# A change to a kernel

A Trainium2 kernel in raw Bass. Each change is traced through the code before it is run; then its result is given, and at the end why.

## The inputs

From the reference program:

~~~python
kernel_name = 'mk_vit_tower_cls_d1_tok_img2048_r4_cd61d4'
~~~

The reference program's inputs, by name, type and shape:

~~~text
x: float32 [16, 256, 64, 2]
cls_tok: float32 [1, 1, 512]
L0_tok_log_dt: float32 [256]
L0_tok_B_ri: float32 [256, 64, 2]
L0_tok_inv_A_real: float32 [256, 64]
L0_tok_A_imag: float32 [256, 64]
L0_attn_gamma: float32 [512]
L0_attn_beta: float32 [512]
L0_attn_W_in: float32 [512, 384]
L0_attn_b_in: float32 [384]
L0_attn_W_out: float32 [128, 512]
L0_attn_b_out: float32 [512]
L0_attn_W_skip: float32 [512, 512]
L0_attn_b_skip: float32 [512]
L0_ffn_gate_w: float32 [512, 8]
L0_ffn_w_gate: float32 [8, 512, 352]
L0_ffn_w_up: float32 [8, 512, 352]
L0_ffn_w_down: float32 [8, 352, 512]
L0_ffn_sw_gate: float32 [512, 704]
L0_ffn_sw_up: float32 [512, 704]
L0_ffn_sw_down: float32 [704, 512]
~~~

## The kernel

This version passes the check below. Parts that the changes do not touch are left out, as marked.

~~~python
import concourse.bass as bass
from concourse import mybir
from contextlib import ExitStack
F32 = mybir.dt.float32
F16 = mybir.dt.float16
I32 = mybir.dt.int32
ALU = mybir.AluOpType
ACT = mybir.ActivationFunctionType
AX = mybir.AxisListType
P = 128
B, T, N, D = 16, 256, 64, 512
S = 128
E, H = 8, 352
HS = 2 * H
EPS = 1e-5
KD = D // P
J = T // 2
NB = 8
NA = D // NB
TC = 16
JC = TC // 2
NCH = T // TC
TOK = B * TC
TILES = 1 + 2 * NCH
SHM = 5
SHT = HS - SHM * P
KH = (H + P - 1) // P
HK = [min(P, H - i * P) for i in range(KH)]
SW, SX, SY = 64.0, 256.0, 4.0
SXW = 1.0 / (SX * SW)
CAP = ((B * T + 1 + P - 1) // P + 1) * P
NSLOT = (2 * (B * T + 1) + E * (P - 1)) // P + 1
NSLOT += NSLOT % 2
ZERO = E * CAP
ZT = NSLOT - 2 * (B * T + 1) // P
DUMP = ZERO + ZT * P
NR = DUMP + 2 * P
UG = (KD // 2) * 2 * 2 * H
# ... lines 39 to 43 left out
def at_least(eng, sem, value):
    if isinstance(value, int) and value <= 0:
        return
    eng.wait_ge(sem, value)
def apart(eng, sem):
    eng.sem_inc(sem, 1)
# ... lines 50 to 52 left out
    def take(self, shape, dt):
        n = (1 if dt == F16 else 2)
        for d in shape[1:]:
            n *= d
        v = self.ap[:, self.at:self.at + n]
        self.at += n
        if dt != F16:
            v = v.bitcast(dt)
        names = "abcde"[:len(shape) - 1]
        if len(names) > 1:
            v = v.rearrange("p (" + " ".join(names) + ") -> p " + " ".join(names), **dict(zip(names, shape[1:])))
        return v
class Chain:
    def __init__(self, eng, sem):
        self.eng, self.sem, self.n = eng, sem, 0
        self.loop = None
    def value(self):
        if self.loop is None:
# ... lines 71 to 73 left out
    def do(self, ins):
        ins.then_inc(self.sem, 1)
        self.n += 1
    def sync(self):
        self.eng.wait_ge(self.sem, self.value())
    def link(self, ins):
        self.do(ins)
        self.sync()
# ... lines 82 to 88 left out
def vit_tower(nc, x, cls_tok, log_dt, b_ri, inv_a_real, a_imag, gamma, beta, w_in, b_in, w_out, b_out,
              w_skip, b_skip, gate_w, w_gate, w_up, w_down, sw_gate, sw_up, sw_down, out):
    top = ExitStack()
    def sem(name):
        return top.enter_context(nc.semaphore(name))
    def sb_in(stack):
        return lambda name, shape, dt: stack.enter_context(nc.sbuf_tensor(name, shape, dt))
    hs_d = nc.dram_tensor("h_tok", [NCH, TOK, D], F32).ap()
    xs_d = nc.dram_tensor("x_slots", [NR, XW], F16).ap()
    rs_d = nc.dram_tensor("sums", [(TILES + 1 + ZT) * P, D], F32).ap()
    w16_d = nc.dram_tensor("w_halves", [2 * E, P, UW], F16).ap()
    with top:
        keep = sb_in(top)
        psum = [top.enter_context(nc.psum_tensor(f"bank{i}", [P, D], F32)) for i in range(8)]
        tok = keep("tok", [P, TILES], I32)
        run = keep("run", [P, E], F32)
        ident16 = keep("ident16", [P, P], F16)
        pcol = keep("pcol", [P, 1], F32)
        zrow = keep("zrow", [P, XW], F16)
        rev = keep("rev", [P, 2, E], F32)
        tbl = keep("tbl", [P, 5, NSLOT], I32)
        jn = keep("jn", [P, NSLOT], F32)
        jp = keep("jp", [P, NSLOT], F32)
        jf = keep("jf", [P, TILES], F32)
        ecap = keep("ecap", [P, E], F32)
        one8 = keep("one8", [P, E], F32)
# ... lines 115 to 120 left out
        wsgu = high.take([P, KD, 2, 2 * HS], F16)
        wsd = high.take([P, SHM + 1, 2, D], F16)
        win = high.take([P, KD, 2, 3 * S], F16)
        wskip = high.take([P, KD, 2, D], F16)
        wout = high.take([P, 2, D], F16)
        late = Region(high.ap[:, high.at:])
        x2T = high.take([P, 2, KD, TOK], F16)
        x3T = high.take([P, 2, KD, TOK], F16)
        gT = high.take([P, SHM + 1, 2, TOK], F16)
        xf = high.take([P, 2, D], F32)
        gw = sb("gw", [P, KD, 2, E], F16)
        brow = sb("brow", [33, D], F16)
        ones_row = sb("ones_row", [33, P], F16)
        tri = sb("tri", [P, P], F16)
        ones16 = sb("ones16", [P, P], F16)
        cb = sb("cb", [P, 3], F32)
        cbh = sb("cbh", [P, 1], F32)
        mask0 = sb("mask0", [P, 1], F32)
        dump_s = sb("dump_s", [P, 2], F32)
        cT = low.take([P, 2, J, B], F32)
        pet = low.take([P, 2, J, NB], F32)
        pg = low.take([P, 2, NB, J], F32)
        ph = low.take([P, 2, NB, J], F32)
        early = Region(low.ap[:, low.at:])
        et = low.take([P, 4, JC, NA], F32)
        pp = low.take([P, 2, JC, NB, B], F32)
        pt = low.take([P, 2, JC, NB, B], F32)
        ea = low.take([P, 2, JC, NA], F32)
        with ExitStack() as ph0:
# ... lines 150 to 165 stand in the diff
            bet = t0("bet", [P, KD], F32)
# ... lines 167 to 174 stand in the diff
            io2 = t0("io2", [P, NSLOT], I32)
# ... lines 176 to 186 stand in the diff
            p_ct = sem("p_ct")
            p_tp = sem("p_tp")
            p_te = sem("p_te")
# ... lines 190 to 196 stand in the diff
            jobs = [("win", rows(w_in), 3 * S)]
            jobs += [("wskip", rows(w_skip), D)]
            jobs += [("wout", w_out.rearrange("(k p) n -> p k n", p=P), D)]
            jobs += [("gw", rows(gate_w), E)]
            for kind, w in (("g", sw_gate), ("u", sw_up)):
                r = rows(w)
                jobs += [(kind + "0", r[:, :, 0:SHM * P // 2], SHM * P // 2), (kind + "1", r[:, :, SHM * P // 2:SHM * P], SHM * P // 2),
                         (kind + "t", r[:, :, SHM * P:HS], SHT)]
            jobs += [("d0", sw_down[0:4 * P, :].rearrange("(k p) n -> p k n", p=P), D)]
            jobs += [("d1", sw_down[4 * P:5 * P, :].rearrange("(k p) n -> p k n", p=P), D)]
            jobs += [("d2", sw_down[5 * P:HS, :].rearrange("(k p) n -> p k n", k=1), D)]
            def half(kind, h):
                if kind == "win":
                    return win[:, :, h, :]
                if kind == "wskip":
                    return wskip[:, :, h, :]
                if kind == "wout":
                    return wout[:, h:h + 1, :]
                if kind == "gw":
                    return gw[:, :, h, :]
                if kind == "d0":
                    return wsd[:, 0:4, h, :]
                if kind == "d1":
                    return wsd[:, 4:5, h, :]
                if kind == "d2":
                    return wsd[SHT:2 * SHT, 5:6, h, :]
                c0 = 0 if kind[0] == "g" else SHM * P
                if kind[1] == "t":
                    c0, n = 2 * SHM * P + (0 if kind[0] == "g" else SHT), SHT
                else:
                    n = SHM * P // 2
                    c0 += int(kind[1]) * n
                return wsgu[:, :, h, c0:c0 + n]
            def staged(i):
# ... lines 231 to 239 stand in the diff
                sp.dma_start(dtj[:], log_dt.rearrange("(j t) -> j t", t=2)).then_inc(p_in, 16)
                sp.dma_start(aj[:, 0, :], inv_a_real.rearrange("(j t) n -> j (t n)", t=2)).then_inc(p_in, 16)
                sp.dma_start(aj[:, 1, :], a_imag.rearrange("(j t) n -> j (t n)", t=2)).then_inc(p_in, 16)
                sp.dma_start(bj[:], b_ri.rearrange("(j t) n r -> j (t n) r", t=2)).then_inc(p_in, 16)
                sp.dma_start(gam[:], gamma.rearrange("(k p) -> p k", p=P), allow_slow_non_contiguous=True).then_inc(p_in, 16)
                sp.dma_start(bet[:], beta.rearrange("(k p) -> p k", p=P), allow_slow_non_contiguous=True).then_inc(p_in, 16)
                sp.dma_start(bin_[:], b_in.rearrange("(k p) -> p k", p=P), allow_slow_non_contiguous=True).then_inc(p_in, 16)
                sp.dma_start(bo[:, 0, :], b_out.rearrange("(a n) -> a n", a=1)).then_inc(p_in, 16)
                sp.dma_start(bo[:, 1, :], b_skip.rearrange("(a n) -> a n", a=1)).then_inc(p_in, 16)
# ... lines 249 to 259 stand in the diff
                    sp.dma_start(none[:, z, :], zrow[:].bitcast(I32)).then_inc(p_z, 16)
                sp.wait_ge(p_z, 16 * ZT)
                for z in range(ZT):
                    sp.dma_start(none[:, z, D + E:D + E + 1], zt[:, z:z + 1], allow_slow_non_contiguous=True).then_inc(p_z, 16)
                sp.wait_ge(p_z, 32 * ZT)
            @block.gpsimd
            def _(gp):
                nc.gpsimd.memset(ident16[:], 0.0).then_inc(p_gp, 1)
                nc.gpsimd.memset(identf[:], 0.0).then_inc(p_gp, 1)
                nc.gpsimd.memset(tri[:], 1.0).then_inc(p_gp, 1)
                nc.gpsimd.memset(ones16[:], 1.0).then_inc(p_gp, 1)
                nc.gpsimd.memset(zrow[:], 0.0).then_inc(p_gp, 1)
                nc.gpsimd.memset(ones_row[:], 1.0).then_inc(p_gp, 1)
                gp.wait_ge(p_gp, 6)
                for m in (ident16, identf):
                    nc.gpsimd.affine_select(out=m[:], in_=m[:], compare_op=ALU.not_equal, fill=1.0, base=0,
                                            pattern=[[-1, P]], channel_multiplier=1).then_inc(p_gp, 1)
                nc.gpsimd.affine_select(out=tri[:], in_=tri[:], compare_op=ALU.is_gt, fill=0.0, base=0,
                                        pattern=[[1, P]], channel_multiplier=-1).then_inc(p_gp, 1)
                nc.gpsimd.iota(io[:], pattern=[[0, 2], [1, E]], base=0, channel_multiplier=0).then_inc(p_gp, 1)
                nc.gpsimd.iota(pi[:], pattern=[[0, 1]], base=0, channel_multiplier=1).then_inc(p_gp, 1)
                nc.gpsimd.iota(tok[:], pattern=[[P, TILES]], base=0, channel_multiplier=1).then_inc(p_gp, 1)
                nc.gpsimd.iota(zrow[:, 2 * D + 16:2 * D + 18].bitcast(I32), pattern=[[0, 1]], base=TILES * P, channel_multiplier=1).then_inc(p_gp, 1)
# ... lines 283 to 334 stand in the diff
                    nc.scalar.activation(pet[:, r].rearrange("p j n -> p n j"), pe_[:, r], ACT.Copy)
# ... lines 336 to 368 stand in the diff
                dtb = pw_[:, 0, 0:2].rearrange("p (t o) -> p t o", o=1).broadcast_to([P, 2, N])
                two = lambda ap: ap.rearrange("p (t n) -> p t n", t=2)
                link(TT(two(w(2)), two(w(1)), dtb, ALU.mult))
                link(TS(w(2), w(2), -0.5, None, ALU.mult))
                link(TT(two(w(3)), two(aj[:, 1, :]), dtb, ALU.mult))
                link(TS(w(3), w(3), 0.5, None, ALU.mult))
                link(TS(w(4), w(2), -1.0, 1.0, ALU.mult, ALU.add))
                link(TT(w(5), w(4), w(4), ALU.mult))
                link(TT(w(6), w(3), w(3), ALU.mult))
                link(TT(w(7), w(5), w(6), ALU.add))
                link(nc.vector.reciprocal(w(8), w(7)))
                link(TS(w(9), w(2), 1.0, None, ALU.add))
                link(TT(w(10), w(9), w(4), ALU.mult))
# ... lines 382 to 388 stand in the diff
                link(TT(w(13), bi, w(3), ALU.mult))
                link(TT(w(12), w(12), w(13), ALU.subtract))
                link(TT(w(14), br, w(3), ALU.mult))
                link(TT(w(15), bi, w(4), ALU.mult))
                link(TT(w(14), w(14), w(15), ALU.add))
                link(TT(two(w(16)), two(w(8)), dtb, ALU.mult))
# ... lines 395 to 439 stand in the diff
                        w = b[:, r:r + 1].rearrange("p r (o j) -> p r o j", o=1).broadcast_to([P, 2, n, J])
# ... lines 441 to 459 stand in the diff
        hc = mixed.take([P, 2, D], F32)
        sg = gated.take([P, H], F32)
        gx = gated.take([P, H], F32)
        gh = gated.take([P, 2, H], F16)
        gT2 = [gated.take([P, 2, KH, P], F16) for b in range(2)]
        x2w = Region(sb("x2w", [P, 4 * D], F16)[:])
        results = Region(x2w.ap)
        x2r = x2w.take([P, 2, 2, D], F16)
        yo = [results.take([P, D], F32) for b in range(2)]
        x3w = sb("x3w", [P, 2, XW], F16)
        x3r = x3w[:, :, 0:2 * D].rearrange("p i (h d) -> p i h d", h=2)
        x3e = x3w[:, :, 2 * D:2 * D + 32].bitcast(F32)
        x3t = x3w[:, :, 2 * D:2 * D + 32].bitcast(I32)
        h2 = sb("h2", [P, 2, D], F32)
        r_o = sb("r_o", [P, 2, D], F32)
        stat = sb("stat", [P, 2, 2, 6], F32)
        mv = sb("mv", [P, 2, 2, 2], F32)
        sc = sb("sc", [P, 8, 2], F32)
        pwc = sb("pwc", [P, 2, 2], F32)
        ir = sb("ir", [P, 2], F32)
        gates = Region(sb("gates", [P, 10 * TOK], F16)[:])
# ... lines 481 to 489 left out
        carry = sb("carry", [P, B], F32)
        fix = sb("fix", [P, B], F32)
# ... lines 492 to 512 left out
        HK2 = KD // 2
# ... lines 514 to 519 left out
        xT = [slots_in.take([P, 2, KD, P], F16) for b in range(UNROLL)]
        ext = [slots_in.take([P, 16], F32) for b in range(UNROLL)]
        BX = [psum[0], psum[3]]
        BU = [psum[1], psum[2]]
        BD, BS, BY, BG, BB = psum[3], psum[4], psum[5], psum[6], psum[7]
# ... lines 525 to 579 left out
        def iterate(eng, body, chain=None, per=None):
# ... lines 581 to 583 left out
            with eng.Fori(LOOP0, LOOP1) as k:
                if chain is not None:
                    chain.enter(k, LOOP0, per)
                body(k)
            if chain is not None:
# ... lines 589 to 594 left out
        GB, UB, TB, DB = psum[1], psum[2], psum[6], psum[5]
# ... lines 596 to 633 left out
        with nc.Block() as block:
            @block.sync
            def _(sp):
# ... lines 637 to 639 left out
                def load_unit(u):
                    for g, w in enumerate((w_g, w_u)):
                        sp.dma_start(rgu[:, g], one(w, u).rearrange("u p k n -> (u p) k n")).then_inc(c_wi, 16)
                    e, c = u // 2, u % 2 * (D // 2)
                    src = w_down[bass.ds(e, 1), :, bass.ds(c, D // 2)].rearrange("e h d -> (e h) d")
                    sp.dma_start(rdn[:, 0:2, :], src[0:2 * P].rearrange("(k p) d -> p k d", p=P)).then_inc(c_wi, 16)
                    sp.dma_start(rdn[0:HK[2], 2, :], src[2 * P:H]).then_inc(c_wi, 16)
                def store_unit(u):
                    dst = one(w16_d, u).rearrange("u p n -> (u p) n")
                    sp.dma_start(dst[:, 0:UG], hgu[:].rearrange("p k h n -> p (k h n)")).then_inc(c_wo, 16)
                    sp.dma_start(dst[:, UG:UW], hdn[:].rearrange("p k h n -> p (k h n)")).then_inc(c_wo, 16)
# ... lines 651 to 654 left out
                def body(k):
                    if htok(k + 1):
# ... lines 657 to 660 left out
                        src = hs_d[bass.ds(n - 1, 1)].rearrange("q (i p) d -> p (q i) d", p=P)
                        sp.dma_start(hx[:], src).then_inc(c_hx, 16)
                    elif k + 1 == 0:
                        sp.dma_start(hx[:, 0, :], cls_tok.rearrange("a b d -> (a b) d").broadcast_to([P, D])).then_inc(c_hx, 16)
# ... lines 665 to 669 left out
                    if isinstance(k, int) and k == NCH:
                        sp.wait_ge(c_ri, 1)
                        for e in range(E):
                            row = sp.value_load(runi[0:1, e:e + 1], min_val=0, max_val=ZERO - 3 * P)
                            sp.dma_start(xs_d[bass.ds(row, 3 * P), :].bitcast(I32).rearrange("(i p) w -> p i w", p=P),
                                         zrow[:].bitcast(I32).rearrange("p (o w) -> p o w", o=1).broadcast_to([P, 3, XW // 2])).then_inc(c_z, 16)
# ... lines 676 to 681 left out
                    if has(k - 1):
# ... lines 683 to 685 left out
                        dst = rs_d[bass.ds(r0 * P, tiles(n) * P)].rearrange("(i p) d -> p i d", p=P)
                        sp.dma_start(dst, r_o[:, 0:tiles(n), :]).then_inc(c_ro, 16)
                    if htok(k + 2):
                        n = k + 2
                        sp.wait_ge(c_toke, n * 2)
                        dst = hs_d[bass.ds(n - 1, 1)].rearrange("q (c t) (b a) -> b (q c) t a", t=TC, a=NA)
                        for b in range(NB):
                            sp.dma_start(dst[b], hst[b * B:(b + 1) * B].rearrange("c j t a -> c (j t) a")).then_inc(c_hst, 16)
# ... lines 694 to 708 left out
                sp.dma_start(out[:, 0, :], rs_d[0:1, :].broadcast_to([B, D])).then_inc(d_cl, 16)
# ... lines 710 to 714 left out
            def _(gp):
                ch = Chain(gp, c_p)
                gp.wait_ge(c_cst, 1)
                def link(ins):
                    ch.link(ins)
                    apart(gp, c_sep)
                TT, TS = nc.gpsimd.tensor_tensor, nc.gpsimd.tensor_scalar
# ... lines 722 to 725 left out
                def body(k):
                    if has(k + 1):
                        n = k + 1
                        gp.wait_ge(c_st2, n + 1)
                        at_least(gp, c_xf2, n)
                        at_least(gp, c_prom, n)
                        apart(gp, c_sep)
# ... lines 733 to 742 left out
                    if has(k - 1):
                        n = k - 1
                        at_least(gp, c_sca, n * 64)
                        link(nc.gpsimd.tensor_copy(x3t[:, 0:tiles(n), E], tok[:, bass.ds(rows_of(n), tiles(n))]))
                        gp.wait_ge(c_sl, n + 1)
                        gp.wait_ge(c_hi3, n * 2 + 2)
                        gp.wait_ge(c_lo3, n * 2 + 2)
                        if isinstance(k, int) and k == LAST:
                            gp.wait_ge(c_z, 16 * E)
                        apart(gp, c_sep)
# ... lines 753 to 758 left out
                    if has(k):
                        n, nt = k, tiles(k)
                        for i in range(nt):
                            gp.wait_ge(c_st3, n * 2 + (i + 1) * 2 // nt)
                            at_least(gp, c_xf3, n * 2)
                            apart(gp, c_sep)
# ... lines 765 to 767 left out
                    if htok(k):
                        gp.wait_ge(c_wh, k)
                        for g in range(2):
                            TT(hgu[:, :, 1, g * H:(g + 1) * H], rgu[:, g], hgu[:, :, 0, g * H:(g + 1) * H], ALU.subtract)
                        TT(hdn[:, 0:2, 1, :], rdn[:, 0:2, :], hdn[:, 0:2, 0, :], ALU.subtract)
                        TT(hdn[0:HK[2], 2, 1, :], rdn[0:HK[2], 2, :], hdn[0:HK[2], 2, 0, :], ALU.subtract).then_inc(c_wl, 1)
                iterate(gp, body, ch, PER_POOL)
                gp.wait_ge(c_sca, 64 * (NCH + 1))
                gp.wait_ge(c_ro, 16 * (NCH + 1))
                gp.wait_ge(d_t2, 1)
                apart(gp, d_seg)
                def powers(i, b):
                    gp.wait_ge(d_ld, i + 1)
                    at_least(gp, d_wv, i - 1)
                    nc.gpsimd.tensor_tensor(ex[:, b % 2, 0, :], base[:], ld[:, b % 2, :], ALU.pow).then_inc(d_ex, 1)
                def add_rows(i, b):
                    gp.wait_ge(d_ye, i + 1)
                    apart(gp, d_seg)
                    for h in range(2):
                        if isinstance(i, int) and i < 3:
                            at_least(gp, d_ys[h], (i + 1 - h) // 2 * 16)
                        else:
                            done = gp.value_load(tbl[0:1, 2 + h, bass.ds(i, 1)], min_val=16, max_val=8 * NSLOT)
                            gp.wait_ge(d_ys[h], done)
                        apart(gp, d_seg)
# ... lines 793 to 798 left out
                over_tiles(gp, combine)
# ... lines 800 to 802 left out
            def _(pe):
                MM = nc.tensor.matmul
                def split3(dst, stat_of, mov_of, steps):
                    last = None
                    parts = [(0, 0), (0, 1), (1, 0)]
                    for s_, step in enumerate(steps):
                        for a, b in parts:
                            last = MM(dst, stat_of(step, a), mov_of(step, b),
                                      start=(s_ == 0 and a + b == 0), stop=(s_ == len(steps) - 1 and a == 1))
                    return last
                def transposes(bank, rows):
                    for h in range(2):
                        for c in range(KD):
                            last = nc.tensor.transpose(bank[:].bitcast(F16)[:, (h * KD + c) * P:(h * KD + c + 1) * P],
                                                       rows[:, h, c * P:(c + 1) * P], ident16[:])
                    return last
                def features(k):
# ... lines 820 to 823 left out
                    for j in range(JC):
                        for f in range(2):
                            for t in range(2):
                                q = slice(t * N, (t + 1) * N)
                                last = MM(BU[t][:, j * NA:(j + 1) * NA], pp[q, f, j].rearrange("p b c -> p (b c)"),
                                          ea[q, f, j, :], start=(f == 0), stop=(f == 1))
                                if j == JC - 1 and f == 1:
                                    last.then_inc(c_tokm, 1)
# ... lines 832 to 840 left out
                def body(k):
                    if has(k - 1):
# ... lines 843 to 845 left out
                        for m in range(SHM + 1):
                            at_least(pe, c_gm, n * 6 + m - 1)
                            bank = BU[m % 2]
                            if m < SHM:
                                for g in range(2):
                                    c0 = g * SHM * P + m * P
                                    last = split3(bank[:, g * TOK:g * TOK + w], lambda s_, a: wsgu[:, s_, a, c0:c0 + P],
                                                  lambda s_, b: x3T[:, b, s_, 0:w], range(KD))
                            else:
                                last = split3(bank[:, 0:w], lambda s_, a: wsgu[:, s_, a, 2 * SHM * P:2 * HS],
                                              lambda s_, b: x3T[:, b, s_, 0:w], range(KD))
                            last.then_inc(c_up, 1)
# ... lines 858 to 862 left out
                    def project(i):
# ... lines 864 to 869 left out
                        t = slice(i * P, (i + 1) * P)
# ... lines 871 to 874 left out
                        MM(BY[:], ones_row[:], brow[:], start=False, stop=True).then_inc(c_out, 2 // tiles(n))
                    def shared_down(i):
# ... lines 877 to 885 left out
                        last = MM(BD[:], gT[SHT:P, SHM, 0, t], wsd[SHT:P, SHM, 1, :], start=False, stop=True)
                        last.then_inc(c_dn, 2 // tiles(n))
# ... lines 888 to 891 left out
                    if has(k + 1):
# ... lines 893 to 897 left out
                        for q in range(tiles(n)):
                            transposes((psum[0], BG)[q], x2r[:, q]).then_inc(c_t2, 2 // tiles(n))
# ... lines 900 to 907 left out
                    for m in range(3):
                        if has(k + 1):
# ... lines 910 to 912 left out
                            dst = (BG[:, 0:w], BB[:, 0:w], BG[:, TOK:TOK + w])[m]
                            last = split3(dst, lambda s_, a: win[:, s_, a, m * S:(m + 1) * S],
                                          lambda s_, b: x2T[:, b, s_, 0:w], range(KD))
                            if m == 2:
                                last.then_inc(c_gt, 1)
                        if m == 1 and has(k) and tiles(k) == 2:
                            rows3(k, 1)
                    if has(k):
                        n = k
                        pe.wait_ge(c_e3, (n + 1) * 2)
                        for i in range(tiles(n)):
                            t = slice(i * P, (i + 1) * P)
                            last = split3(BS[:, i * E:(i + 1) * E], lambda s_, a: x3T[:, a, s_, t],
                                          lambda s_, b: gw[:, s_, b, :], range(KD))
                        last.then_inc(c_rt, 1)
# ... lines 928 to 930 left out
                def gate_up(i, b, unit):
                    pe.wait_ge(d_xl[b], xcount(i, b))
                    at_least(pe, d_gf, i)
                    for c in range(KD):
                        for a, w in ((0, 0), (0, 1), (1, 0)):
# ... lines 936 to 938 left out
                            last = MM(UB[:, 0:H], xT[b][:, a, c, :], wexp[:, u, o + H:o + 2 * H], start=s_, stop=e_)
                    last.then_inc(d_gu, 1)
                def down(i, b, unit):
                    pe.wait_ge(d_ge, i + 1)
                    at_least(pe, d_ye, i)
                    for c in range(KH):
                        for a, w in ((0, 0), (0, 1), (1, 0)):
                            o = UG + (c * 2 + w) * (D // 2)
                            last = MM(DB[:], gT2[b % 2][0:HK[c], a, c, :], wexp[0:HK[c], bass.ds(unit, 2), o:o + D // 2],
                                      start=(c == 0 and a + w == 0), stop=(c == KH - 1 and a == 1))
                    last.then_inc(d_dn, 1)
                def prod_T(i):
# ... lines 951 to 953 left out
                    for h in range(2):
                        for c in range(KH):
                            last = nc.tensor.transpose(T16[0:HK[c], (h * KH + c) * P:(h * KH + c + 1) * P],
                                                       gh[:, h, c * P:c * P + HK[c]], ident16[:])
                    last.then_inc(d_gt, 1)
# ... lines 959 to 981 left out
            def _(act):
                A = nc.scalar.activation
                def rows_hi(n, i):
# ... lines 985 to 988 left out
                    A(x3r[:, i, 0, :], xf[:, i, :], ACT.Copy).then_inc(c_hi3, 2 // nt)
                def tok_out(n, half):
                    act.wait_ge(c_tokm, n * 2 - 1 + half)
                    A(hst[:, :, half, :], BU[half][:].rearrange("p (j a) -> p j a", a=NA), ACT.Copy).then_inc(c_toke, 1)
                def silu(n, m):
# ... lines 994 to 997 left out
                    A(sgs[P - p1:P, m % 2, 0:w], BU[m % 2][0:p1, 0:w], ACT.Silu, scale=SXW).then_inc(c_sg, 1)
                def ghigh(n, m):
# ... lines 1000 to 1002 left out
                    A(gT[p0:P, m, 0, 0:w], gf[p0:P, m % 2, 0:w], ACT.Copy).then_inc(c_gh, 1)
                def body(k):
                    if has(k - 1):
                        silu(k - 1, 0)
                    if has(k):
# ... lines 1008 to 1010 left out
                        A(yT[:, 0, 0:w], hsc[:, 0:w], ACT.Copy).then_inc(c_yh, 1)
                    if has(k - 1):
                        silu(k - 1, 1)
                    if has(k):
# ... lines 1015 to 1018 left out
                        A(ir[:], sc[:, 4, :], ACT.Copy).then_inc(c_irc, 1)
                        A(hc[:, 0:nt, :], hx[:, 0:nt, :], ACT.Copy).then_inc(c_prom, 1)
# ... lines 1021 to 1027 left out
                    if has(k + 1):
# ... lines 1029 to 1031 left out
                        A(x2r[:, 0:nt, 0, :], xf[:, 0:nt, :], ACT.Copy).then_inc(c_hi2, 1)
                    if has(k):
                        rows_hi(k, 0)
                    if has(k + 1):
                        n, nt = k + 1, tiles(k + 1)
                        at_least(act, c_out, (k + 1) * 2)
                        for i in range(nt):
                            act.wait_ge(c_t2, n * 2 + (i + 1) * 2 // nt)
                            A(x2T[:, :, :, i * P:(i + 1) * P].rearrange("p h k t -> p (h k) t"),
                              (psum[0], BG)[i][:].bitcast(F16).rearrange("p (c t) -> p c t", t=P), ACT.Copy).then_inc(c_e2, 2 // nt)
                    def rows_t(i):
                        nt = tiles(k)
                        act.wait_ge(c_t3, k * 2 + (i + 1) * 2 // nt)
                        A(x3T[:, :, :, i * P:(i + 1) * P].rearrange("p h k t -> p (h k) t"),
                          BX[i][:].bitcast(F16).rearrange("p (c t) -> p c t", t=P), ACT.Copy).then_inc(c_e3, 2 // nt)
# ... lines 1047 to 1054 left out
                    if htok(k):
# ... lines 1056 to 1059 left out
                        A(rdn[0:HK[2], 2, :], rdn[0:HK[2], 2, :], ACT.Copy, scale=SW).then_inc(c_ws, 1)
                    if has(k) and tiles(k) == 2:
                        rows_t(1)
                    if has(k + 1):
# ... lines 1064 to 1067 left out
                        A(tc[:, 0:w], BG[:, TOK:TOK + w], ACT.Tanh, bias=cb[:, 2:3], scale=SXW).then_inc(c_th, 1)
# ... lines 1069 to 1072 left out
                    if htok(k):
# ... lines 1074 to 1077 left out
                        A(hdn[0:HK[2], 2, 0, :], rdn[0:HK[2], 2, :], ACT.Copy).then_inc(c_wh, 1)
                act.wait_ge(c_cst, 2)
                iterate(act, body)
                def expert(i, b):
                    act.wait_ge(d_gu, i + 1)
                    A(sg[:], GB[:, 0:H], ACT.Silu, scale=SXW).then_inc(d_sg, 1)
                    act.wait_ge(d_gf, i + 1)
                    at_least(act, d_gt, i)
                    A(gh[:, 0, :], gx[:], ACT.Copy).then_inc(d_gh, 1)
                over_tiles(act, expert)
            @block.vector
            def _(v):
                ch = Chain(v, c_v)
                link = ch.link
                TT, TS, STT = nc.vector.tensor_tensor, nc.vector.tensor_scalar, nc.vector.scalar_tensor_tensor
                RED = nc.vector.tensor_reduce
                def tok_e(n, part):
# ... lines 1095 to 1099 left out
                    if part < 4:
                        ins = TT(o(et[:, part]), gq((0, 1, 0, 1)[part]), er((0, 1, 1, 0)[part]), ALU.mult)
# ... lines 1102 to 1109 left out
                def tok_p(n, f):
# ... lines 1111 to 1121 left out
                    else:
                        fl = lambda t: t[:, f - 4].rearrange("p j b c -> p (j b c)")
                        ins = TT(fl(pp), fl(pp), fl(pt), ALU.subtract if f == 4 else ALU.add)
                        if f == 5:
                            ch.sync()
                            ins.then_inc(c_tokp, 1)
                        else:
                            ch.do(ins)
                def glow(n, m):
# ... lines 1131 to 1133 left out
                    TT(low, gf[p0:P, m % 2, 0:w], gT[p0:P, m, 0, 0:w], ALU.subtract).then_inc(c_gl, 1)
                def gprod(n, m):
# ... lines 1136 to 1139 left out
                    STT(gf[p0:P, m % 2, 0:w], u, SXW, sgs[p0:P, m % 2, 0:w], ALU.mult, ALU.mult).then_inc(c_gm, 1)
# ... lines 1141 to 1177 left out
                def scan(n):
# ... lines 1179 to 1195 left out
                    STT(hsc[:, 0:w], al[:, 0:w], SY, tc[:, 0:w], ALU.mult, ALU.mult).then_inc(c_yf, 1)
# ... lines 1197 to 1203 left out
                def rows_lo(n, i):
                    nt = tiles(n)
                    v.wait_ge(c_hi3, n * 2 + (i + 1) * 2 // nt)
                    TT(x3r[:, i, 1, :], xf[:, i, :], x3r[:, i, 0, :], ALU.subtract).then_inc(c_lo3, 2 // nt)
# ... lines 1208 to 1238 left out
                def body(k):
                    def stats2(n):
# ... lines 1241 to 1249 left out
                        for i in range(nt):
                            last = nc.vector.bn_aggr(mv[:, 0, i, :], stat[:, 0, i, :])
                        last.then_inc(c_st2, 1)
                    if has(k - 1):
                        gprod(k - 1, 0)
                    if has(k):
                        w = cols(k)
                        v.wait_ge(c_yh, k + 1)
                        TT(yT[:, 1, 0:w], hsc[:, 0:w], yT[:, 0, 0:w], ALU.subtract).then_inc(c_yl, 1)
# ... lines 1259 to 1280 left out
                    if has(k + 1):
# ... lines 1282 to 1284 left out
                        for i in range(nt):
                            last = TS(xf[:, i, :], hx[:, i, :], mv[:, 0, i, 0:1], sc[:, 3, i:i + 1], ALU.subtract, ALU.mult)
# ... lines 1287 to 1400 left out
~~~

## The check

Each version is built for the chip and then run in the instruction-level simulator with its race detector on. The run must end, and the outputs must be finite and agree with the reference within bounds. A version can fail by a data race, a semaphore race, a deadlock, NaN or inf, wrong values, a read of memory that it has not written, or a refusal by the build. The simulator fills memory that was never written with NaN and refuses most reads of bytes that still belong to an earlier tile.

## Change 1, to the kernel above

~~~diff
--- before.py
+++ after.py
@@ -150,16 +150,13 @@
             t0 = sb_in(ph0)
             pe_ = t0("pe", [P, 2, NB, J], F32)
             xj = t0("xj", [P, B, 2 * N, 2], F32)
-            cj = early.take([P, 2, B, 2 * N], F32)
-            ctmp = early.take([P, 2, B // 2, 2 * N], F32)
-            itmp = late.take([P, 2, B // 2, 2 * N], F32)
             bj = t0("bj", [P, 2 * N, 2], F32)
             aj = t0("aj", [P, 2, 2 * N], F32)
             dtj = t0("dtj", [P, 2], F32)
             pw_ = t0("pw_", [P, 24, 2 * N], F32)
             dj = t0("dj", [P, 2, 2 * N], F32)
             mtmp = late.take([P, 2, 2, 4 * J], F32)
-            sq = early.take([P, 4, 2, J], F32)
+            sq = late.take([P, 4, 2, J], F32)
             identf = t0("identf", [P, P], F32)
             gam = t0("gam", [P, KD], F32)
             gams = t0("gams", [P, KD], F32)
@@ -167,8 +164,10 @@
             bin_ = t0("bin_", [P, 3], F32)
             bo = t0("bo", [1, 3, D], F32)
             st = [t0(f"st{i}", [P, 4, D], F32) for i in range(2)]
+            st += [early.take([P, 4, D], F32) for i in range(3)]
             st += [xj[:, h * 8:(h + 1) * 8].rearrange("p c (u n) r -> p (c u n r)", u=2).rearrange("p (k n) -> p k n", n=D)
                    for h in range(2)]
+            NST = len(st)
             io = t0("io", [P, 2, E], I32)
             pi = t0("pi", [P, 1], I32)
             io1 = t0("io1", [P, TILES], I32)
@@ -176,11 +175,10 @@
             zt = t0("zt", [P, ZT], I32)
             p_in = sem("p_in")
             p_x = sem("p_x")
-            st_in = [sem(f"st_in{b}") for b in range(4)]
-            st_sc = sem("st_sc")
+            st_in = [sem(f"st_in{b}") for b in range(NST)]
+            p_sc = sem("p_sc")
             st_hi = sem("st_hi")
             st_lo = sem("st_lo")
-            st_lv = sem("st_lv")
             p_act = sem("p_act")
             p_gp = sem("p_gp")
             p_v = sem("p_v")
@@ -190,7 +188,8 @@
             p_cb = sem("p_cb")
             p_z = sem("p_z")
             p_f = sem("p_f")
-            p_cf = sem("p_cf")
+            p_xt = sem("p_xt")
+            p_dc = sem("p_dc")
             p_pe = sem("p_pe")
             def rows(w):
                 return w.rearrange("(k p) n -> p k n", p=P)
@@ -231,9 +230,8 @@
                 kind, src, n = jobs[i]
                 k = src.shape[1]
                 if kind == "d2":
-                    return st[i % 4][SHT:2 * SHT, 0:1, 0:n]
-                return st[i % 4][:, 0:k, 0:n]
-            on_pool = lambda i: i < len(jobs) - 4
+                    return st[i % NST][SHT:2 * SHT, 0:1, 0:n]
+                return st[i % NST][:, 0:k, 0:n]
             block = ph0.enter_context(nc.Block())
             @block.sync
             def _(sp):
@@ -249,11 +247,10 @@
                 sp.dma_start(xj[:].rearrange("j c n r -> j c (n r)"),
                              x.rearrange("c (j t) n r -> j c (t n r)", t=2)).then_inc(p_x, 16)
                 for i, (kind, src, n) in enumerate(jobs):
-                    at_least(sp, st_lo, i - 3)
-                    if i == 2:
-                        sp.wait_ge(p_ct, 2)
-                        sp.wait_ge(p_cf, 4)
-                    sp.dma_start(staged(i), src).then_inc(st_in[i % 4], 16)
+                    at_least(sp, st_lo, i - NST + 1)
+                    if i == NST - 2:
+                        sp.wait_ge(p_xt, 8)
+                    sp.dma_start(staged(i), src).then_inc(st_in[i % NST], 16)
                 sp.wait_ge(p_gp, 16)
                 none = xs_d[ZERO:ZERO + ZT * P, :].bitcast(I32).rearrange("(z p) w -> p z w", p=P)
                 for z in range(ZT):
@@ -283,52 +280,32 @@
                 nc.gpsimd.iota(io1[:], pattern=[[P, TILES]], base=0, channel_multiplier=0).then_inc(p_gp, 1)
                 nc.gpsimd.iota(io2[:], pattern=[[1, NSLOT]], base=0, channel_multiplier=0).then_inc(p_gp, 1)
                 nc.gpsimd.iota(zt[:], pattern=[[P, ZT]], base=(TILES + 1) * P, channel_multiplier=1).then_inc(p_gp, 1)
-                TT = nc.gpsimd.tensor_tensor
-                gp.wait_ge(p_x, 16)
-                gp.wait_ge(p_f, 1)
-                for h in range(2):
-                    c = slice(h * (B // 2), (h + 1) * (B // 2))
-                    f = lambda i: pw_[:, i:i + 1, :].broadcast_to([P, B // 2, 2 * N])
-                    at_least(gp, p_cf, 2 * h)
-                    TT(itmp[:, 0], xj[:, c, :, 0], f(14), ALU.mult)
-                    TT(itmp[:, 1], xj[:, c, :, 1], f(12), ALU.mult).then_inc(p_cf, 1)
-                    gp.wait_ge(p_cf, 2 * h + 1)
-                    TT(cj[:, 1, c], itmp[:, 0], itmp[:, 1], ALU.add).then_inc(p_cf, 1)
-                for i, (kind, src, n) in enumerate(jobs):
-                    if on_pool(i):
-                        gp.wait_ge(st_hi, i + 1)
-                        TT(half(kind, 1), staged(i), half(kind, 0), ALU.subtract).then_inc(st_lo, 1)
             @block.scalar
             def _(act):
                 act.wait_ge(p_in, 9 * 16)
                 nc.scalar.activation(pw_[:, 0, 0:2], dtj[:], ACT.Exp).then_inc(p_act, 1)
                 nc.scalar.activation(pw_[:, 1, :], aj[:, 0, :], ACT.Exp).then_inc(p_act, 1)
-                nc.scalar.activation(gams[:], gam[:], ACT.Copy, scale=SW).then_inc(st_sc, 1)
-                act.wait_ge(st_sc, 1)
-                def scale(i):
-                    act.wait_ge(st_in[i % 4], 16 * (i // 4 + 1))
-                    if jobs[i][0] == "win":
-                        act.wait_ge(p_cb, 1)
-                        for k in range(KD):
-                            last = nc.scalar.activation(staged(i)[:, k, :], staged(i)[:, k, :], ACT.Copy, scale=gams[:, k:k + 1])
-                    else:
-                        last = nc.scalar.activation(staged(i), staged(i), ACT.Copy, scale=SW)
-                    last.then_inc(st_sc, 1)
+                nc.scalar.activation(gams[:], gam[:], ACT.Copy, scale=SW).then_inc(p_sc, 1)
                 def coefficients(g):
                     r, c0 = g // 4, (g % 4) * 4
-                    act.wait_ge(p_tp, g + 2)
+                    act.wait_ge(p_xt, g + 1)
                     nc.scalar.activation(cT[:, r, :, c0:c0 + 4].rearrange("p j c -> p c j"),
                                          psum[1 + g % 6][:].rearrange("p (c j) -> p c j", c=4), ACT.Copy).then_inc(p_te, 1)
-                scale(0)
+                for g in range(6):
+                    coefficients(g)
                 for i, (kind, src, n) in enumerate(jobs):
-                    if i + 1 < len(jobs):
-                        scale(i + 1)
-                    act.wait_ge(st_sc, i + 2)
-                    if kind == "d2":
-                        nc.scalar.activation(wsd[0:SHT, SHM:SHM + 1, 0, :], staged(i), ACT.Copy)
-                    nc.scalar.activation(half(kind, 0), staged(i), ACT.Copy).then_inc(st_hi, 1)
-                    if i in (4, 8):
-                        for g in range(i - 4, i):
+                    act.wait_ge(st_in[i % NST], 16 * (i // NST + 1))
+                    if kind == "win":
+                        act.wait_ge(p_sc, 1)
+                        for k in range(KD):
+                            last = nc.scalar.activation(win[:, k, 0, :], staged(i)[:, k, :], ACT.Copy, scale=gams[:, k:k + 1])
+                    else:
+                        if kind == "d2":
+                            nc.scalar.activation(wsd[0:SHT, SHM:SHM + 1, 0, :], staged(i), ACT.Copy, scale=SW)
+                        last = nc.scalar.activation(half(kind, 0), staged(i), ACT.Copy, scale=SW)
+                    last.then_inc(st_hi, 1)
+                    if i == 0:
+                        for g in range(6, 8):
                             coefficients(g)
                 act.wait_ge(p_pe, 1)
                 for r in range(2):
@@ -336,33 +313,53 @@
             @block.tensor
             def _(pe):
                 pe.wait_ge(p_gp, 8)
-                pe.wait_ge(st_in[0], 16)
-                pe.wait_ge(p_in, 9 * 16)
-                for m in range(3):
-                    for k in range(KD):
-                        last = nc.tensor.matmul(psum[7][:, m:m + 1], st[0][:, k, m * S:(m + 1) * S],
-                                                bet[:, k:k + 1], start=(k == 0), stop=(k == KD - 1))
-                last.then_inc(p_cb, 1)
+                def turn(g):
+                    r, c0 = g // 4, (g % 4) * 4
+                    if g >= 6:
+                        pe.wait_ge(p_te, g - 5)
+                    for c in range(4):
+                        last = nc.tensor.transpose(psum[1 + g % 6][:, c * J:(c + 1) * J],
+                                                   xj[:, c0 + c, :, r], identf[:])
+                    last.then_inc(p_xt, 1)
                 pe.wait_ge(p_ct, 1)
                 for r in range(2):
                     last = nc.tensor.transpose(psum[0][:, r * J:(r + 1) * J], dj[:, r, :], identf[:])
                 last.then_inc(p_tp, 1)
-                pe.wait_ge(p_ct, 2)
-                for g in range(8):
-                    r, c0 = g // 4, (g % 4) * 4
-                    if g == 4:
-                        pe.wait_ge(p_cf, 4)
-                    if g >= 6:
-                        pe.wait_ge(p_te, g - 5)
-                    for c in range(4):
-                        last = nc.tensor.transpose(psum[1 + g % 6][:, c * J:(c + 1) * J],
-                                                   cj[:, r, c0 + c, :], identf[:])
-                    last.then_inc(p_tp, 1)
+                pe.wait_ge(p_f, 1)
+                for r in range(2):
+                    last = nc.tensor.transpose(psum[7][:, r * J:(r + 1) * J], pw_[:, 12 + 2 * r, :], identf[:])
+                last.then_inc(p_tp, 1)
+                pe.wait_ge(p_x, 16)
+                for g in range(6):
+                    turn(g)
+                pe.wait_ge(st_in[0], 16)
+                pe.wait_ge(p_in, 9 * 16)
+                pe.wait_ge(p_dc, 1)
+                for m in range(3):
+                    for k in range(KD):
+                        last = nc.tensor.matmul(psum[0][:, m:m + 1], st[0][:, k, m * S:(m + 1) * S],
+                                                bet[:, k:k + 1], start=(k == 0), stop=(k == KD - 1))
+                last.then_inc(p_cb, 1)
+                for g in range(6, 8):
+                    turn(g)
             @block.vector
             def _(v):
                 ch = Chain(v, p_v)
                 link = ch.link
                 TT, TS, STT = nc.vector.tensor_tensor, nc.vector.tensor_scalar, nc.vector.scalar_tensor_tensor
+                v.wait_ge(p_gp, 16)
+                ch.do(TS(rev[:], io[:], -1.0, float(E), ALU.mult, ALU.add))
+                ch.do(TS(run[:], io[:, 0, :], float(CAP), None, ALU.mult))
+                ch.do(TS(ecap[:], io[:, 0, :], -float(CAP), None, ALU.mult))
+                ch.do(nc.vector.tensor_copy(jf[:], io1[:]))
+                ch.do(nc.vector.tensor_copy(jn[:], io2[:]))
+                ch.do(TS(jp[:], io2[:], float(P), None, ALU.mult))
+                ch.do(nc.vector.memset(one8[:], 1.0))
+                ch.do(nc.vector.memset(brow[:], 0.0))
+                for tab in (pe_, pg):
+                    ch.do(nc.vector.memset(tab[:, 0, 0:1, :], 1.0))
+                    ch.do(nc.vector.memset(tab[:, 1, 0:1, :], 0.0))
+                link(nc.vector.tensor_copy(pcol[:], pi[:]))
                 v.wait_ge(p_in, 9 * 16)
                 v.wait_ge(p_act, 2)
                 w = lambda i: pw_[:, i, :]
@@ -382,7 +379,6 @@
                 link(TT(w(10), w(10), w(6), ALU.subtract))
                 link(TT(dj[:, 0, :], w(10), w(8), ALU.mult))
                 link(TS(w(11), w(3), 2.0, None, ALU.mult))
-                v.wait_ge(p_gp, 16)
                 TT(dj[:, 1, :], w(11), w(8), ALU.mult).then_inc(p_ct, 1)
                 br, bi = bj[:, :, 0], bj[:, :, 1]
                 link(TT(w(12), br, w(4), ALU.mult))
@@ -395,45 +391,10 @@
                 link(TS(w(16), w(16), 2.0, None, ALU.mult))
                 link(TT(w(12), w(12), w(16), ALU.mult))
                 TT(w(14), w(14), w(16), ALU.mult).then_inc(p_f, 1)
-                v.wait_ge(p_f, 1)
-                v.wait_ge(p_x, 16)
-                for h in range(2):
-                    c = slice(h * (B // 2), (h + 1) * (B // 2))
-                    f = lambda i: pw_[:, i:i + 1, :].broadcast_to([P, B // 2, 2 * N])
-                    ch.do(TT(ctmp[:, 0], xj[:, c, :, 0], f(12), ALU.mult))
-                    link(TT(ctmp[:, 1], xj[:, c, :, 1], f(14), ALU.mult))
-                    ins = TT(cj[:, 0, c], ctmp[:, 0], ctmp[:, 1], ALU.subtract)
-                    if h == 0:
-                        link(ins)
-                    else:
-                        ins.then_inc(p_ct, 1)
-                link(TS(rev[:], io[:], -1.0, float(E), ALU.mult, ALU.add))
-                link(nc.vector.tensor_copy(pcol[:], pi[:]))
-                link(TS(mask0[:], pcol[:], 0.0, None, ALU.is_equal))
-                link(TS(run[:], io[:, 0, :], float(CAP), None, ALU.mult))
-                ch.do(TS(ecap[:], io[:, 0, :], -float(CAP), None, ALU.mult))
-                ch.do(nc.vector.tensor_copy(jf[:], io1[:]))
-                ch.do(nc.vector.tensor_copy(jn[:], io2[:]))
-                ch.do(TS(jp[:], io2[:], float(P), None, ALU.mult))
-                link(nc.vector.memset(one8[:], 1.0))
-                link(TS(dump_s[:, 0:1], mask0[:], -1.0, 1.0, ALU.mult, ALU.add))
-                link(TS(dump_s[:, 1:2], pcol[:], float(DUMP + P), dump_s[:, 0:1], ALU.add, ALU.mult))
-                link(TS(dump_s[:, 0:1], pcol[:], float(DUMP), dump_s[:, 0:1], ALU.add, ALU.mult))
-                v.wait_ge(p_cb, 1)
-                link(TT(cb[:], psum[7][:, 0:3], bin_[:], ALU.add))
-                link(TS(cbh[:], cb[:, 0:1], 0.5, None, ALU.mult))
-                link(TT(bo[:, 2, :], bo[:, 0, :], bo[:, 1, :], ALU.add))
-                link(nc.vector.memset(brow[:], 0.0))
-                link(TS(brow[0:1, :], bo[:, 2, :], SW * SY, None, ALU.mult))
-                link(STT(brow[32:33, :], bo[:, 2, :], SW * SY, brow[0:1, :], ALU.mult, ALU.subtract))
-                link(nc.vector.memset(pe_[:, 0, 0:1, :], 1.0))
-                for tab in (pe_, pg, ph):
-                    if tab is not pe_:
-                        link(nc.vector.memset(tab[:, 0, 0:1, :], 1.0))
-                    link(nc.vector.memset(tab[:, 1, 0:1, :], 0.0))
-                v.wait_ge(p_tp, 1)
-                for r in range(2):
-                    link(nc.vector.tensor_copy(pe_[:, r, 1, :], psum[0][:, r * J:(r + 1) * J]))
+                def csq(dst, a):
+                    ch.do(TT(mtmp[:, 0, :, 0:J], a, a, ALU.mult))
+                    link(STT(dst[:, 1], a[:, 0], 2.0, a[:, 1], ALU.mult, ALU.mult))
+                    link(TT(dst[:, 0], mtmp[:, 0, 0, 0:J], mtmp[:, 0, 1, 0:J], ALU.subtract))
                 def cmul(dst, a, b, n):
                     m = lambda i: mtmp[:, i].rearrange("p r (n j) -> p r n j", j=J)[:, :, 0:n, :]
                     for r in range(2):
@@ -441,19 +402,53 @@
                         (ch.do if r == 0 else link)(TT(m(r), a, w, ALU.mult))
                     ch.do(TT(dst[:, 0], m(0)[:, 0], m(1)[:, 1], ALU.subtract))
                     link(TT(dst[:, 1], m(0)[:, 1], m(1)[:, 0], ALU.add))
-                for n, tab in enumerate((pe_, pg, ph)):
-                    cmul(sq[:, 0, :, :].rearrange("p r (o j) -> p r o j", o=1), tab[:, 0:2, 1:2, :], tab[:, 0:2, 1, :], 1)
-                    cmul(tab[:, 0:2, 2:4, :], tab[:, 0:2, 0:2, :], sq[:, 0], 2)
-                    cmul(sq[:, 1, :, :].rearrange("p r (o j) -> p r o j", o=1), sq[:, 0].rearrange("p r (o j) -> p r o j", o=1), sq[:, 0], 1)
-                    cmul(tab[:, 0:2, 4:8, :], tab[:, 0:2, 0:4, :], sq[:, 1], 4)
-                    if tab is pe_:
-                        apart(v, p_pe)
-                    if n < 2:
-                        cmul((pg, ph)[n][:, 0:2, 1:2, :], sq[:, 1].rearrange("p r (o j) -> p r o j", o=1), sq[:, 1], 1)
-                for i, (kind, src, n) in enumerate(jobs):
-                    if not on_pool(i):
-                        v.wait_ge(st_hi, i + 1)
-                        TT(half(kind, 1), staged(i), half(kind, 0), ALU.subtract).then_inc(st_lv, 1)
+                def low_half(i):
+                    kind = jobs[i][0]
+                    v.wait_ge(st_hi, i + 1)
+                    if kind == "win":
+                        for k in range(KD):
+                            last = STT(win[:, k, 1, :], staged(i)[:, k, :], gams[:, k:k + 1], win[:, k, 0, :], ALU.mult, ALU.subtract)
+                    else:
+                        last = STT(half(kind, 1), staged(i), SW, half(kind, 0), ALU.mult, ALU.subtract)
+                    last.then_inc(st_lo, 1)
+                d = lambda tab, i: tab[:, :, i, :]
+                v.wait_ge(p_tp, 1)
+                link(nc.vector.tensor_copy(d(pe_, 1), psum[0][:, 0:2 * J].rearrange("p (r j) -> p r j", r=2)))
+                apart(v, p_dc)
+                csq(d(pe_, 2), d(pe_, 1))
+                csq(d(pe_, 4), d(pe_, 2))
+                csq(d(pg, 1), d(pe_, 4))
+                cmul(pe_[:, :, 3:4, :], pe_[:, :, 1:2, :], d(pe_, 2), 1)
+                cmul(pe_[:, :, 5:8, :], pe_[:, :, 1:4, :], d(pe_, 4), 3)
+                apart(v, p_pe)
+                csq(d(pg, 2), d(pg, 1))
+                csq(d(pg, 4), d(pg, 2))
+                csq(sq[:, 0], d(pg, 4))
+                cmul(pg[:, :, 3:4, :], pg[:, :, 1:2, :], d(pg, 2), 1)
+                cmul(pg[:, :, 5:8, :], pg[:, :, 1:4, :], d(pg, 4), 3)
+                csq(sq[:, 1], sq[:, 0])
+                csq(sq[:, 2], sq[:, 1])
+                v.wait_ge(p_tp, 2)
+                link(nc.vector.tensor_copy(d(ph, 0), psum[7][:, 0:2 * J].rearrange("p (r j) -> p r j", r=2)))
+                low_half(0)
+                cmul(ph[:, :, 1:2, :], ph[:, :, 0:1, :], sq[:, 0], 1)
+                low_half(1)
+                cmul(ph[:, :, 2:4, :], ph[:, :, 0:2, :], sq[:, 1], 2)
+                cmul(ph[:, :, 4:8, :], ph[:, :, 0:4, :], sq[:, 2], 4)
+                for i in range(2, 8):
+                    low_half(i)
+                link(TS(mask0[:], pcol[:], 0.0, None, ALU.is_equal))
+                link(TS(dump_s[:, 0:1], mask0[:], -1.0, 1.0, ALU.mult, ALU.add))
+                link(TS(dump_s[:, 1:2], pcol[:], float(DUMP + P), dump_s[:, 0:1], ALU.add, ALU.mult))
+                link(TS(dump_s[:, 0:1], pcol[:], float(DUMP), dump_s[:, 0:1], ALU.add, ALU.mult))
+                v.wait_ge(p_cb, 1)
+                link(TT(cb[:], psum[0][:, 0:3], bin_[:], ALU.add))
+                link(TS(cbh[:], cb[:, 0:1], 0.5, None, ALU.mult))
+                link(TT(bo[:, 2, :], bo[:, 0, :], bo[:, 1, :], ALU.add))
+                link(TS(brow[0:1, :], bo[:, 2, :], SW * SY, None, ALU.mult))
+                link(STT(brow[32:33, :], bo[:, 2, :], SW * SY, brow[0:1, :], ALU.mult, ALU.subtract))
+                for i in range(8, len(jobs)):
+                    low_half(i)
         mixed = Region(sb("mixed", [P, 8 * D], F16)[:])
         gated = Region(mixed.ap)
         hx = mixed.take([P, 2, D], F32)
~~~

### Trace

1. Hunks in order.
- Buffers: `cj`, `ctmp` and `itmp` go; `sq` moves from `early` to `late`.
- Stages: three `early` tiles join `st`, so NST=7 (0-1 own, 2-4 early, 5-6 the halves of `xj`).
- Semaphores: seven `st_in`; `p_sc`, `p_xt`, `p_dc` come; `st_sc`, `st_lv`, `p_cf` go.
- SP: waits `st_lo >= i-6`, and `p_xt >= 8` at i=5.
- Pool: the coefficient products and low halves go.
- Act: no in-place scaling; high halves straight from the stage; coefficients 0-5 first, 6-7 after job 0.
- PE: transposes of raw `xj` into banks 1-6, of rows 12 and 14 into bank 7; bias matmuls into bank 0.
- Vector: constants first, new `csq`, low halves by STT, `ph` seeded with the coefficient.

2. Space. `early` now holds 3 x 4*512*4 = 24 KiB, against 16+8+4 = 28 KiB before. `late` holds `mtmp` 8 KiB plus `sq` 4 KiB, against 16 KiB before. Both shrink. The views of `xj` each cover 8*128*2 = 2048 floats = 4x512, which matches `[P, 4, D]`.

3. Does any stage get overwritten too early? Thirteen jobs: win, wskip, wout, gw, six gate/up pieces, three down pieces. Job i reuses the slot of job i-7. Job 7 waits `st_lo >= 1`, job 8 waits 2, job 12 waits 6, so jobs 0..i-7 have finished their low half. Each low half waits `st_hi >= i+1`, so Act has also finished reading. `st_lo` now has one incrementer, Vector, in job order.

4. Slot 0 has a third reader: the PE bias matmuls read `st[0][:, k, ...]`. Formerly Act waited `p_cb` before touching win; that wait is gone, and `low_half(0)` does not wait `p_cb` either. Can job 7's DMA overwrite slot 0 while PE reads it? SP passed `sp.wait_ge(p_xt, 8)` at i=5, before issuing job 7. The eighth `p_xt` increment sits on the last transpose of `turn(7)`, which PE issues after the bias matmuls. The Trainium skill's TensorE page states that matmuls start and complete in program order, so the eighth increment implies that slot 0 has been read. The block that could have raced is held by that wait. Act no longer writes slot 0, so the matmul sees raw weights, as before.

5. Slots 5 and 6 lie over `xj`. Its only readers now are the eight turns, each taking four c values for one r. All are complete at `p_xt` = 8. Job 6 follows job 5 on SP. Slots 2-4 are loaded at once; in this phase nothing else printed lives in `early`, since `cj`, `ctmp` and `sq` left it.

6. Load semaphores. `st_in[0]` takes 16 for job 0, then 32 for job 7, and Act waits 16*(i//7+1). The second load cannot start before the first is consumed, so no two loads share a count in flight.

7. PSUM. Bank 0: PE writes two transposes, `p_tp`=1; Vector copies under `link`, which waits for completion, then `apart(v, p_dc)`. PE waits `p_dc >= 1` before the bias matmuls in bank 0, and Vector reads columns 0:3 after `p_cb`. Bank 7: two transposes after `p_f`, `p_tp`=2, Vector waits 2. Banks 1-6: turn g fills 1+g%6, Act drains it after `p_xt >= g+1`. Turn 6 rewrites bank 1 after `p_te >= 1`, turn 7 rewrites bank 2 after 2. The three bias groups in bank 0 run one after another, so a later first_mm spoils no open sum.

8. Deadlock. Act: both Exps need only loads; coefficients 0-5 need turns 0-5. PE: `p_gp >= 8`, `p_ct >= 1`, `p_f >= 1`, `p_x`, turns 0-5, then `st_in[0]`, `p_in`, `p_dc`. Vector raises `p_ct` and `p_f` before it waits `p_tp >= 1`, and raises `p_dc` right after its first copy. Turns 6 and 7 need `p_te` 1 and 2, already produced. SP at i=5 then moves on. Vector's `low_half(7)` needs job 7, which needs `st_lo >= 1`, given by `low_half(0)`. Job 12 needs `st_lo` 6, given by the loop over 2..7. Act's final `p_pe` is raised before any low half. The early `p_gp` 16 on Vector counts 6+2+1+4+3 = 16 Pool increments that wait on no other engine. No cycle appears.

9. Arithmetic of the tables. `pe_`: 0 by memset, 1 copied, 2 and 4 squared, 3 = 1*2, 5:8 = 1:4 times 4. `pg[1]` = power 8, 2 and 4 squared, 3 and 5:8 as above; `sq[0]` = power 64, `sq[1]` = 128, `sq[2]` = 256. `ph[0]` = f, `ph[1]` = f*64, 2:4 = 0:2 times 128, 4:8 = 0:4 times 256. `csq` writes 2*a0*a1 and a0²-a1², with the mtmp product waited by the following `link`. Every index is written before use. `mtmp` with n=3 or 4 fits in 4J.

10. Is f applied exactly once? Formerly `cj` = xj*f with real 12 and imaginary 14; now `cT` is raw x and `ph` carries f. Row 12+2r gives 12 and 14, and the transpose lays (t n) on partitions and j along the row, as in `cT`. A token value must be c times one factor from each table: `et` spans NA=64 (8x8) and `pp` spans NB x B. Lines 1095-1121 are partly left out, so the exact operand names cannot be read; the shapes put `ph` with `cT` in `pp`, and f passes through a product linearly in any case unless b=0 is skipped. The printed combine works over all of `pp`, which shows no skip.

11. Weight halves. High: fp16(w*SW), for win fp16(w*gams). Low: STT gives w*SW minus high, for win w*gams[:, k] minus `win[:, k, 0, :]`. `gams` is waited by Act through `p_sc`, and Vector gets it through `st_hi`. Shapes: `[P,4,512]` for wskip, `[P,1,512]` for wout, partitions 64:128 for d2 on all three operands. Both SBUF tensor inputs therefore start in the same quadrant, clear of the Vector hang rule. The extra d2 copy precedes the increment on Act and now carries scale=SW itself.

12. Stale reads on Vector. The opening `ch.do` group writes distinct buffers, and the closing `link` on `pcol` waits for the chain. `mask0` and the `dump_s` steps each link. `ph[0]` is linked before its first cmul. Row 12 was linked, and row 14 carries `p_f` itself. `brow` is zeroed in the first group, then written at rows 0 and 32 later.

13. Operand legality. `xj[:, c0 + c, :, r]` is fp32 with step 2, partitions from dim 0 alone and element-aligned; no cited rule bars it on a PE read. The PSUM copies have one PSUM input each, fp32.

14. Weighing. No fault was met. The riskiest new access is job 7's load over slot 0 without a `p_cb` wait; `sp.wait_ge(p_xt, 8)` closes it through PE order. The remaining doubt is the unseen use of `ph` in the token product. The forecast is that the version passes.

Verdict before the run: it passes the check (chance of passing: 87 in 100).

### Result

The version passed the check. It also gave the right result on a Trainium2 chip.

## Why change 1 passed

A near version failed with a data race:

~~~text
PsumBankConflict: PSUM bank conflict (core 0): PE WRITE(bank0) and the earlier DVE READ(bank0) both use PSUM bank 0, partitions 0-31, and nothing orders them: the earlier instruction is DVE instruction #39 and engine PE is only synchronized with DVE instructions through #38.
Prior Instruction I-306 : DVE TensorCopy wait:S[p_tp]>=1 out=[dt.float32@pe_set+128:[[2048, 128], [1024, 2], [1, 128]]] in=[dt.float32@bank0_set:[[512, 128], [1, 256]]]  update:S[p_v]++1
[cut]
~~~

From that version to this one:

~~~diff
--- before.py
+++ after.py
@@ -190,4 +190,5 @@
             p_f = sem("p_f")
             p_xt = sem("p_xt")
+            p_dc = sem("p_dc")
             p_pe = sem("p_pe")
             def rows(w):
@@ -327,5 +328,5 @@
                 pe.wait_ge(p_f, 1)
                 for r in range(2):
-                    last = nc.tensor.transpose(psum[0][:, (2 + r) * J:(3 + r) * J], pw_[:, 12 + 2 * r, :], identf[:])
+                    last = nc.tensor.transpose(psum[7][:, r * J:(r + 1) * J], pw_[:, 12 + 2 * r, :], identf[:])
                 last.then_inc(p_tp, 1)
                 pe.wait_ge(p_x, 16)
@@ -334,7 +335,8 @@
                 pe.wait_ge(st_in[0], 16)
                 pe.wait_ge(p_in, 9 * 16)
+                pe.wait_ge(p_dc, 1)
                 for m in range(3):
                     for k in range(KD):
-                        last = nc.tensor.matmul(psum[7][:, m:m + 1], st[0][:, k, m * S:(m + 1) * S],
+                        last = nc.tensor.matmul(psum[0][:, m:m + 1], st[0][:, k, m * S:(m + 1) * S],
                                                 bet[:, k:k + 1], start=(k == 0), stop=(k == KD - 1))
                 last.then_inc(p_cb, 1)
@@ -413,4 +415,5 @@
                 v.wait_ge(p_tp, 1)
                 link(nc.vector.tensor_copy(d(pe_, 1), psum[0][:, 0:2 * J].rearrange("p (r j) -> p r j", r=2)))
+                apart(v, p_dc)
                 csq(d(pe_, 2), d(pe_, 1))
                 csq(d(pe_, 4), d(pe_, 2))
@@ -427,5 +430,5 @@
                 csq(sq[:, 2], sq[:, 1])
                 v.wait_ge(p_tp, 2)
-                link(nc.vector.tensor_copy(d(ph, 0), psum[0][:, 2 * J:4 * J].rearrange("p (r j) -> p r j", r=2)))
+                link(nc.vector.tensor_copy(d(ph, 0), psum[7][:, 0:2 * J].rearrange("p (r j) -> p r j", r=2)))
                 low_half(0)
                 cmul(ph[:, :, 1:2, :], ph[:, :, 0:1, :], sq[:, 0], 1)
@@ -440,5 +443,5 @@
                 link(TS(dump_s[:, 0:1], pcol[:], float(DUMP), dump_s[:, 0:1], ALU.add, ALU.mult))
                 v.wait_ge(p_cb, 1)
-                link(TT(cb[:], psum[7][:, 0:3], bin_[:], ALU.add))
+                link(TT(cb[:], psum[0][:, 0:3], bin_[:], ALU.add))
                 link(TS(cbh[:], cb[:, 0:1], 0.5, None, ALU.mult))
                 link(TT(bo[:, 2, :], bo[:, 0, :], bo[:, 1, :], ALU.add))
~~~

PSUM bank 0 is the tightest place. PE fills it with the `dj` transposes, Vector copies `psum[0][:, 0:2 * J]` after `v.wait_ge(p_tp, 1)`, and PE then writes the bias columns there. `link` waits for that copy, `apart(v, p_dc)` signals it, and `pe.wait_ge(p_dc, 1)` holds the bias matmuls.

The message names the pair: DVE instruction #39, I-306, the copy from bank 0 waiting `p_tp>=1`, against a PE write to bank 0. PE knew Vector only through #38, which a count of Vector's printed instructions shows to be the product that carries `p_f`. The PE instruction is not named, but in the near version the bias matmuls used bank 7 and the turns banks 1-6, so it is the coefficient transpose, which that version put at `psum[0][:, (2 + r) * J:(3 + r) * J]` after only `pe.wait_ge(p_f, 1)`. Its columns are disjoint from those read.

The deciding rule is in the message and the PSUM skill page alike: two engines on one bank and quadrant must be ordered, whatever the columns. The passing version puts these transposes in bank 7, which nothing printed in this block writes again, and Vector reads them after `p_tp` reaches 2. The bias sums take bank 0 in exchange, which is why `p_dc` exists. No run of a version with that swap but without `p_dc` is shown.

The trace in hindsight. Step 7 decided it: it walked bank 0 through `p_tp`, the linked copy, `p_dc` and the bias matmuls, and put the coefficient transposes alone in bank 7. Step 4 closed the other real risk, slot 0, through `p_xt` and PE's order of completion. Recounts agree: 13 jobs, `st_lo` thresholds of 1, 2 and 6 for jobs 7, 8 and 12, 16 Pool increments, 28 against 24 KiB in `early`. Step 10 rested partly on left-out lines and on shapes for how `ph` meets `cT`; the pass and the right chip result settle that doubt.

To carry over. When a change packs a second PE result into a PSUM bank, or swaps which bank holds it, check that PE waits for the other engine's finished read of that bank, unless that read itself waits for this PE result; disjoint columns in the same quadrant do not replace that order.
